# A change to a kernel

A Trainium2 kernel in Tile for eight cores. Each change is traced through the code before it is run; then its result is given, and at the end why.

## The inputs

From the reference program:

~~~python
kernel_name = 'mk_cond_resid_d4_seqx_r8_66fecd'
~~~

The reference program's inputs, by name, type and shape, before any split over the cores:

~~~text
x: bfloat16 [64, 32, 256]
cond_2048: bfloat16 [64, 256]
L0_cond_ada_w: bfloat16 [256, 1536]
L0_cond_ada_b: bfloat16 [1536]
L0_cond_qkv_w: bfloat16 [256, 6144]
L0_cond_qkv_b: bfloat16 [6144]
L0_cond_out_w: bfloat16 [2048, 256]
L0_cond_out_b: bfloat16 [256]
L0_cond_ffn_w1: bfloat16 [256, 1024]
L0_cond_ffn_b1: bfloat16 [1024]
L0_cond_ffn_w2: bfloat16 [1024, 256]
L0_cond_ffn_b2: bfloat16 [256]
L1_cond_W_ih: bfloat16 [256, 768]
L1_cond_W_hh: bfloat16 [256, 768]
L1_cond_b_ih: bfloat16 [768]
L1_cond_b_hh: bfloat16 [768]
L2_cond_rms_weight: bfloat16 [256]
L2_cond_Wk: bfloat16 [256, 256]
L2_cond_Wo: bfloat16 [256, 256]
L2_cond_ln_gamma: bfloat16 [256]
L2_cond_ln_beta: bfloat16 [256]
L3_cond_coupling: bfloat16 [256, 256]
L3_cond_bias: bfloat16 [256]
~~~

## The kernel

This version passes the check below.

~~~python
import math
import concourse.bass as bass
import concourse.tile as tile
from concourse import mybir
from concourse.masks import make_identity
F32 = mybir.dt.float32
BF16 = mybir.dt.bfloat16
ACT = mybir.ActivationFunctionType
ALU = mybir.AluOpType
AX = mybir.AxisListType
PE, DVE, ACTE, POOL = (mybir.EngineType.PE, mybir.EngineType.DVE, mybir.EngineType.Activation, mybir.EngineType.Pool)
DT = 0.01
A1 = 0.5 * DT
EPS_FHN = 0.08
ALPHA = 0.7
BETA = 0.8
CLAMP = 20.0
SHIFT = ALPHA / BETA
KAPPA = 0.5 * DT * EPS_FHN
A_ADA, A_QKV, A_OWN, A_END = 0, 12, 60, 76
R_OUT, R_F2, R_RMS, R_GAM, R_BET, R_L3B, R_C1, R_END = 0, 2, 4, 6, 8, 10, 12, 14
def input_shard_spec():
    return {"x": (("core_a", "core_b", "hbm"), None, None)}
def kernel(tc, ins, outs):
    nc = tc.nc
    out = outs[0]
    pid = nc.scalar.partition_id()
    with tc.sbuf_pool(name="const", bufs=1) as cp, tc.sbuf_pool(name="work", bufs=2) as wp:
        ident = cp.tile([128, 128], BF16, name="ident")
        make_identity(nc, ident[:])
        rowsA = cp.tile([A_END, 128], BF16, name="rowsA")
        rowsB = cp.tile([R_END, 128], BF16, name="rowsB")
        x_tok = cp.tile([128, 2, 256], BF16, name="x_tok")
        nc.sync.dma_start(out=x_tok[:], in_=ins["x"][:, :, :].rearrange("(g b) t d -> (b t) g d", g=2))
        nc.scalar.dma_start(out=rowsA[A_OWN:A_OWN + 16, :], in_=ins["cond_2048"][bass.ds(pid * 8, 8), :].rearrange("b (c p) -> (b c) p", p=128))
        nc.sync.dma_start(out=rowsA[A_ADA:A_ADA + 12, :], in_=ins["L0_cond_ada_b"][:].rearrange("(r p) -> r p", p=128))
        nc.sync.dma_start(out=rowsA[A_QKV:A_QKV + 48, :], in_=ins["L0_cond_qkv_b"][:].rearrange("(r p) -> r p", p=128))
        asrc = ins["L0_cond_ada_w"][:, :].rearrange("(k p) m -> p k m", p=128)
        ada_w1 = cp.tile([128, 2, 512], BF16, name="ada_w1")
        nc.sync.dma_start(out=ada_w1[:], in_=asrc[:, :, 0:512])
        qkv_w = [cp.tile([128, 2, 3, 512], BF16, name=f"qkv_w{i}") for i in range(4)]
        qsrc = ins["L0_cond_qkv_w"][:, :].rearrange("(k p) (w m) -> p k w m", p=128, w=3)
        for i in range(4):
            for w in (1, 0, 2):
                nc.sync.dma_start(out=qkv_w[i][:, :, w, :], in_=qsrc[:, :, w, i * 512:(i + 1) * 512])
        ada_w2 = cp.tile([128, 2, 1024], BF16, name="ada_w2")
        nc.sync.dma_start(out=ada_w2[:], in_=asrc[:, :, 512:1536])
        for row, key in ((R_OUT, "L0_cond_out_b"), (R_F2, "L0_cond_ffn_b2"), (R_RMS, "L2_cond_rms_weight"),
                         (R_GAM, "L2_cond_ln_gamma"), (R_BET, "L2_cond_ln_beta"), (R_L3B, "L3_cond_bias")):
            nc.sync.dma_start(out=rowsB[row:row + 2, :], in_=ins[key][:].rearrange("(r p) -> r p", p=128))
        nc.sync.dma_start(out=rowsB[R_C1:R_C1 + 2, :], in_=ins["cond_2048"][1, :].rearrange("(r p) -> r p", p=128))
        b1row = cp.tile([1, 1024], BF16, name="b1row")
        nc.sync.dma_start(out=b1row[:], in_=ins["L0_cond_ffn_b1"][:].unsqueeze(0))
        brz = cp.tile([2, 512], BF16, name="brz")
        bn = cp.tile([1, 2, 256], BF16, name="bn")
        for i, key in enumerate(("L1_cond_b_ih", "L1_cond_b_hh")):
            nc.sync.dma_start(out=brz[i:i + 1, :], in_=ins[key][0:512].unsqueeze(0))
            nc.sync.dma_start(out=bn[0:1, i, :], in_=ins[key][512:768].unsqueeze(0))
        wnat = cp.tile([128, 3, 2, 256], BF16, name="wnat")
        for j, key in enumerate(("L2_cond_Wk", "L2_cond_Wo", "L3_cond_coupling")):
            nc.sync.dma_start(out=wnat[:, j], in_=ins[key][:, :].rearrange("(k p) m -> p k m", p=128))
        out_w = cp.tile([128, 16, 256], BF16, name="out_w")
        nc.sync.dma_start(out=out_w[:], in_=ins["L0_cond_out_w"][:, :].rearrange("(h p) m -> p h m", p=128))
        w1 = cp.tile([128, 2, 1024], BF16, name="w1")
        nc.sync.dma_start(out=w1[:], in_=ins["L0_cond_ffn_w1"][:, :].rearrange("(k p) m -> p k m", p=128))
        w2 = cp.tile([128, 8, 256], BF16, name="w2")
        nc.sync.dma_start(out=w2[:], in_=ins["L0_cond_ffn_w2"][:, :].rearrange("(k p) m -> p k m", p=128))
        wih = cp.tile([128, 2, 768], BF16, name="wih")
        nc.sync.dma_start(out=wih[:], in_=ins["L1_cond_W_ih"][:, :].rearrange("(k p) m -> p k m", p=128))
        whh = cp.tile([128, 2, 768], BF16, name="whh")
        nc.sync.dma_start(out=whh[:], in_=ins["L1_cond_W_hh"][:, :].rearrange("(k p) m -> p k m", p=128))
        ones = cp.tile([128, 128], BF16, name="ones")
        nc.vector.memset(ones[:], 1.0)
        eps6 = cp.tile([128, 1], F32, name="eps6")
        nc.vector.memset(eps6[:], 1e-6)
        junk = cp.tile([128, 4], F32, name="junk")
        VA = cp.tile([128, A_END], F32, name="VA")
        V = cp.tile([128, R_END], F32, name="V")
        ada1 = cp.tile([128, 4, 8], F32, name="ada1")
        ada2 = cp.tile([128, 8, 8], F32, name="ada2")
        x1s = cp.tile([128, 2, 8, 32], F32, name="x1s")
        x1b = cp.tile([128, 2, 256], BF16, name="x1b")
        x2s = cp.tile([128, 2, 8, 32], F32, name="x2s")
        cown = VA[:, A_OWN:A_OWN + 16].rearrange("p (b c) -> p c b", c=2)
        def mm(o, l, r, start, stop):
            nc.tensor.matmul(o, l, r, start=start, stop=stop, skip_group_check=True)
        with tc.psum_pool(name="ps0", bufs=4) as pp, tc.psum_pool(name="ps0b", bufs=1) as pb, tc.sbuf_pool(name="l1", bufs=1) as gp, \
                tc.sbuf_pool(name="lw", bufs=3) as lw, tc.sbuf_pool(name="l0", bufs=1) as lp:
            def bank(dt=F32, n=512):
                return pp.tile([128, n], dt, name="bank", tag="bank")
            warm = bank()
            for i in range(18):
                mm(warm[:, :256], ones[:], ones[:].unsqueeze(1).broadcast_to([128, 2, 128]), True, True)
            xn = lp.tile([128, 2, 256], BF16, name="xn")
            mv = lp.tile([128, 2, 2], F32, name="mv")
            for g in range(2):
                st = wp.tile([128, 6], F32, name="st")
                nc.vector.bn_stats(st[:], x_tok[:, g, :])
                nc.vector.bn_aggr(mv[:, g, :], st[:])
            sd = lp.tile([128, 2], F32, name="sd")
            rstd = lp.tile([128, 2], F32, name="rstd")
            nc.scalar.activation(sd[:], mv[:, :, 1], ACT.Sqrt, bias=eps6[:], scale=1.0)
            nc.scalar.activation(junk[:, 0:2], sd[:], ACT.Exp, scale=-1.0)
            nc.vector.reciprocal(rstd[:], sd[:])
            for g in range(2):
                nc.vector.tensor_scalar(xn[:, g, :], x_tok[:, g, :], mv[:, g, 0:1], rstd[:, g:g + 1], ALU.subtract, ALU.mult)
            pv = bank(BF16, 1024)
            nc.tensor.transpose(pv[:, :A_END], rowsA[:], ident[:A_END, :A_END])
            condT = lp.tile([128, 2, 8], BF16, name="condT")
            nc.vector.tensor_copy(condT[:].rearrange("p c b -> p b c"), pv[:, A_OWN:A_OWN + 16].rearrange("p (b c) -> p b c", c=2))
            nc.vector.tensor_copy(VA[:], pv[:, :A_END])
            bvb = lp.tile([128, 16], BF16, name="bvb")
            nc.vector.tensor_copy(bvb[:], pv[:, A_QKV + 32:A_QKV + 48])
            def ada_mm(w, n):
                pa = bank()
                pav = pa[:, :n * 8].rearrange("p (m b) -> p m b", b=8)
                for m in range(n):
                    for k in range(2):
                        mm(pav[:, m, :], w[:, k, m * 128:(m + 1) * 128], condT[:, k, :], k == 0, k == 1)
                return pav
            def bc8(ap, n):
                return ap.unsqueeze(2).broadcast_to([128, n, 8])
            pav = ada_mm(ada_w1, 4)
            nc.vector.tensor_tensor(ada1[:, 0:2], pav[:, 0:2], bc8(VA[:, 0:2], 2), ALU.add)
            nc.vector.scalar_tensor_tensor(ada1[:, 2:4], pav[:, 2:4], 1.0, bc8(VA[:, 2:4], 2), ALU.add, ALU.add)
            pxn = [bank(BF16, 1024) for _ in range(2)]
            for c in range(2):
                for g in range(2):
                    nc.tensor.transpose(pxn[c][:, g * 128:(g + 1) * 128], xn[:, g, c * 128:(c + 1) * 128], ident[:])
            x1T = lp.tile([128, 2, 256], BF16, name="x1T")
            b32 = lambda ap: ap.unsqueeze(2).broadcast_to([128, 8, 32])
            t8 = lambda ap: ap.rearrange("p (b t) -> p b t", t=32)
            tmp = [lp.tile([128, 8, 32], F32, name=f"tmp{c}") for c in range(2)]
            for c in range(2):
                nc.vector.tensor_tensor(tmp[c][:], t8(pxn[c][:, 0:256]), b32(ada1[:, 2 + c, :]), ALU.mult)
            nc.gpsimd.tensor_tensor(t8(x1T[:, 0, :]), tmp[0][:], b32(ada1[:, 0, :]), ALU.add)
            nc.vector.tensor_tensor(t8(x1T[:, 1, :]), tmp[1][:], b32(ada1[:, 1, :]), ALU.add)
            for i in range(10):
                mm(warm[:, :256], ones[:], condT[:].rearrange("p c b -> p (c b)").unsqueeze(2).broadcast_to([128, 16, 16]), True, True)
            attnT = lp.tile([128, 16, 256], BF16, name="attnT")
            xT = lp.tile([128, 2, 256], F32, name="xT")
            sc = 128 ** -0.5
            def project(hg):
                W = qkv_w[hg]
                kT = wp.tile([128, 4, 256], BF16, name="kT")
                qT = wp.tile([128, 4, 256], BF16, name="qT")
                vv = wp.tile([128, 2, 512], BF16, name="vv")
                for w, dst in ((1, kT), (0, qT)):
                    for h2 in range(2):
                        pq = bank()
                        for j in range(2):
                            h = h2 * 2 + j
                            for k in range(2):
                                mm(pq[:, j * 256:(j + 1) * 256], W[:, k, w, h * 128:(h + 1) * 128], x1T[:, k, :], k == 0, k == 1)
                        o = dst[:, h2 * 2:h2 * 2 + 2, :]
                        if w == 1:
                            nc.scalar.copy(o.rearrange("p j n -> p (j n)"), pq[:])
                        else:
                            r = A_QKV + hg * 4 + h2 * 2
                            nc.vector.tensor_tensor(o, pq[:].rearrange("p (j n) -> p j n", j=2), VA[:, r:r + 2].unsqueeze(2).broadcast_to([128, 2, 256]), ALU.add)
                return kT, qT, vv
            def project_v(hg, vv):
                for g in range(2):
                    pq = bank()
                    for k in range(2):
                        mm(pq[:], x1T[:, k, g * 128:(g + 1) * 128], qkv_w[hg][:, k, 2, :], k == 0, k == 1)
                    nc.scalar.copy(vv[:, g, :], pq[:])
            def scores(hg, kT, qT):
                ps = bank()
                psv = ps[:, :256].rearrange("p (n t) -> p n t", t=32)
                for g in range(2):
                    for h in range(4):
                        for j in range(4):
                            tk = g * 128 + j * 32
                            mm(psv[32 * j:32 * j + 32, g * 4 + h, :], qT[:, h, tk:tk + 32], kT[:, h, tk:tk + 32], True, True)
                mx = wp.tile([128, 8], F32, name="mx")
                nc.vector.tensor_reduce(mx[:], psv, AX.X, ALU.max)
                sh = wp.tile([128, 8, 32], F32, name="sh")
                nc.vector.tensor_tensor(sh[:], psv, mx[:].unsqueeze(2).broadcast_to([128, 8, 32]), ALU.subtract)
                ex = wp.tile([128, 8, 32], F32, name="ex")
                nc.scalar.activation(ex[:], sh[:], ACT.Exp, scale=sc)
                sm = wp.tile([128, 8], F32, name="sm")
                nc.vector.tensor_reduce(sm[:], ex[:], AX.X, ALU.add)
                rs = wp.tile([128, 8], F32, name="rs")
                nc.vector.reciprocal(rs[:], sm[:])
                pr = wp.tile([128, 8, 32], BF16, name="pr")
                nc.vector.tensor_tensor(pr[:], ex[:], rs[:].unsqueeze(2).broadcast_to([128, 8, 32]), ALU.mult)
                pT = wp.tile([128, 256], BF16, name="pT")
                nc.vector.transpose(pT[:], pr[:].rearrange("p n t -> p (n t)"))
                return pT, ex
            def values(hg, vv, pT):
                po = [pb.tile([128, 512], F32, name=f"po{i}", tag=f"po{i}") for i in range(4)]
                for g in range(2):
                    for h in range(4):
                        for j in range(4):
                            n = g * 4 + h
                            mm(po[j][:, n * 32:n * 32 + 32], vv[32 * j:32 * j + 32, g, h * 128:(h + 1) * 128], pT[32 * j:32 * j + 32, n * 32:n * 32 + 32], True, True)
                for j in range(4):
                    src = po[j][:, :256].rearrange("p (g h t) -> p g h t", g=2, h=4)
                    dst = attnT[:, hg * 4:hg * 4 + 4, :].rearrange("p h (g j t) -> p g j h t", g=2, j=4)[:, :, j]
                    if j % 2 == 0:
                        nc.vector.tensor_copy(dst, src)
                    else:
                        nc.scalar.copy(dst, src)
            def project_out(hg, first, last):
                for g in range(2):
                    for m in range(2):
                        for h in range(4 * hg, 4 * hg + 4):
                            mm(py[:, m * 256 + g * 128:m * 256 + (g + 1) * 128], out_w[:, h, m * 128:(m + 1) * 128], attnT[:, h, g * 128:(g + 1) * 128],
                               first and h == 4 * hg and g == 0 and m == 0, last and h == 15)
            st_ = {}
            for hg in range(4):
                kT, qT, vv = project(hg)
                pT, ex = scores(hg, kT, qT)
                project_v(hg, vv)
                st_[hg] = (vv, pT)
                if hg > 0:
                    values(hg - 1, *st_[hg - 1])
                if hg == 1:
                    px = bank(BF16, 1024)
                    for c in range(2):
                        for g in range(2):
                            o = c * 256 + g * 128
                            nc.tensor.transpose(px[:, o:o + 128], x_tok[:, g, c * 128:(c + 1) * 128], ident[:])
                    nc.scalar.copy(xT[:].rearrange("p c k -> p (c k)"), px[:, :512])
                if hg == 3:
                    py = bank()
                    project_out(0, True, False)
                    project_out(1, False, False)
                    pvb = bank(BF16, 1024)
                    nc.tensor.transpose(pvb[:, :R_END], rowsB[:], ident[:R_END, :R_END])
                    nc.vector.tensor_copy(V[:], pvb[:, :R_END])
                    pav2 = ada_mm(ada_w2, 8)
                    nc.vector.tensor_tensor(ada2[:], pav2, bc8(VA[:, 4:12], 8), ALU.add)
                    nc.vector.tensor_scalar(ada2[:, 4:6], ada2[:, 4:6], 1.0, None, ALU.add)
                    pbv = bank()
                    for m in range(2):
                        for h in range(16):
                            mm(pbv[:, m:m + 1], out_w[:, h, m * 128:(m + 1) * 128], bvb[:, h:h + 1], h == 0, h == 15)
                    ob = lp.tile([128, 2], F32, name="ob")
                    nc.vector.tensor_tensor(ob[:], pbv[:, 0:2], V[:, R_OUT:R_OUT + 2], ALU.add)
                    og = lp.tile([128, 2, 8], F32, name="og")
                    nc.vector.tensor_tensor(og[:], ada2[:, 0:2], bc8(ob[:], 2), ALU.mult)
                    og2 = lp.tile([128, 2, 8], F32, name="og2")
                    nc.vector.tensor_tensor(og2[:], ada2[:, 6:8], bc8(V[:, R_F2:R_F2 + 2], 2), ALU.mult)
                    xg = lp.tile([128, 2, 8, 32], F32, name="xg")
                    xg2 = lp.tile([128, 2, 8, 32], F32, name="xg2")
                    b4 = lambda ap: ap.unsqueeze(3).broadcast_to([128, 2, 8, 32])
                    x4 = xT[:].rearrange("p c (b t) -> p c b t", t=32)
                    nc.gpsimd.tensor_tensor(xg[:], x4, b4(og[:]), ALU.add)
                    nc.gpsimd.tensor_tensor(xg2[:], x4, b4(og2[:]), ALU.add)
                    nc.gpsimd.tensor_tensor(xg2[:], xg2[:], xg[:], ALU.add)
                    project_out(2, False, False)
            values(3, *st_[3])
            nc.scalar.activation(junk[:, 2:4], ex[:, 0, 0:2], ACT.Sqrt)
            project_out(3, False, True)
            moff = lp.tile([128, 128], BF16, name="moff")
            nc.gpsimd.memset(moff[:], -1.0 / 256)
            mdiag = lp.tile([128, 128], BF16, name="mdiag")
            nc.gpsimd.tensor_tensor(mdiag[:], ident[:], moff[:], ALU.add)
            def half(ap, g):
                return ap.rearrange("p c (b t) -> p c b t", t=32)[:, :, 4 * g:4 * g + 4]
            def bh(ap, g):
                return ap[:, :, 4 * g:4 * g + 4].unsqueeze(3).broadcast_to([128, 2, 4, 32])
            def flat(t_):
                return t_[:].rearrange("p c b t -> p c (b t)")
            pr_ = pb.tile([128, 32, 2, 8], F32, name="pr_", tag="po0")
            pz_ = pb.tile([128, 32, 2, 8], F32, name="pz_", tag="po1")
            ph_ = [pb.tile([128, 16, 2, 8, 2], F32, name=f"ph{i}", tag=f"po{2 + i}") for i in range(2)]
            on32 = ones[0:2, 0:1].unsqueeze(2).broadcast_to([2, 8, 32])
            on16 = ones[0:1, 0:1].unsqueeze(2).broadcast_to([1, 8, 16])
            rzv = [(pr_[:, :, c, :].rearrange("p t b -> p b t"), c * 128) for c in range(2)] + \
                  [(pz_[:, :, c, :].rearrange("p t b -> p b t"), 256 + c * 128) for c in range(2)]
            nv = [(th, ph_[th][:, :, c, :, 1].rearrange("p t b -> p b t"), ph_[th][:, :, c, :, 0].rearrange("p t b -> p b t"), c)
                  for th in range(2) for c in range(2)]
            for i, (o, col) in enumerate(rzv):
                mm(o, brz[:, col:col + 128], on32, i % 2 == 0, False)
            for th, oi, oh, c in nv:
                mm(oi, bn[:, 0, c * 128:c * 128 + 128], on16, c == 0, False)
                mm(oh, bn[:, 1, c * 128:c * 128 + 128], on16, False, False)
            wb = pp.tile([128, 512], F32, name="wb", tag="bank")
            def keep_warm(n, src):
                for _ in range(n):
                    mm(wb[:, :256], ones[:], src, True, True)
            keep_warm(6, attnT[:, 15, :])
            hh = [{}, {}]
            for g in range(2):
                d = hh[g]
                t1 = lp.tile([128, 2, 4, 32], F32, name=f"t1_{g}")
                nc.vector.tensor_tensor(t1[:], half(py[:].rearrange("p (c n) -> p c n", c=2), g), bh(ada2[:, 0:2], g), ALU.mult)
                xrb = lp.tile([128, 2, 4, 32], BF16, name=f"xrb{g}")
                nc.vector.tensor_tensor(xrb[:], t1[:], xg[:, :, 4 * g:4 * g + 4], ALU.add)
                xx = lp.tile([128, 2, 4, 32], F32, name=f"xx{g}")
                nc.gpsimd.tensor_tensor(xx[:], t1[:], xg2[:, :, 4 * g:4 * g + 4], ALU.add)
                d.update(t1=t1, xrb=xrb, xx=xx)
            for g in range(2):
                d = hh[g]
                xrb = d["xrb"]
                pc = bank()
                pcv = pc[:, :256].rearrange("p (c n) -> p c n", c=2)
                for m in range(2):
                    mm(pcv[:, m], mdiag[:], flat(xrb)[:, m], m == 0, False)
                    mm(pcv[:, m], moff[:], flat(xrb)[:, 1 - m], False, True)
                keep_warm(3, xrb[:].rearrange("p c b t -> p (c b t)"))
                sq = lp.tile([128, 2, 128], BF16, name=f"sq{g}")
                nc.scalar.activation(sq[:], pcv, ACT.Square)
                d.update(pc=pc, sq=sq)
            for g in range(2):
                d = hh[g]
                pc, sq = d["pc"], d["sq"]
                for m in range(2):
                    mm(pc[:, 256:257], sq[:, m], ones[:, 0:1], False, m == 1)
                keep_warm(3, sq[:].rearrange("p c n -> p (c n)"))
                xs = lp.tile([128, 2, 4, 32], F32, name=f"xs{g}")
                nc.vector.tensor_tensor(xs[:], pc[:, :256].rearrange("p (c b t) -> p c b t", c=2, b=4), bh(ada2[:, 4:6], g), ALU.mult)
                sd2 = lp.tile([128, 1], F32, name=f"sd2{g}")
                nc.scalar.activation(sd2[:], pc[:, 256:257], ACT.Sqrt, bias=eps6[:], scale=1.0 / 256)
                rs2 = lp.tile([128, 1], F32, name=f"rs2{g}")
                nc.vector.reciprocal(rs2[:], sd2[:])
                dg = lp.tile([128, 128], BF16, name=f"dg{g}")
                nc.vector.tensor_scalar(dg[:], ident[:], rs2[:], None, ALU.mult)
                mm(pc[:, 384:512], ones[:], dg[:], False, True)
                keep_warm(4, dg[:].unsqueeze(1).broadcast_to([128, 2, 128]))
                t2 = lp.tile([128, 2, 4, 32], F32, name=f"t2_{g}")
                nc.vector.tensor_tensor(flat(t2), flat(xs), pc[:, 384:512].unsqueeze(1).broadcast_to([128, 2, 128]), ALU.mult)
                x2T = lp.tile([128, 2, 4, 32], BF16, name=f"x2T{g}")
                nc.vector.tensor_tensor(x2T[:], t2[:], bh(ada2[:, 2:4], g), ALU.add)
                d.update(x2T=x2T)
            for g in range(2):
                d = hh[g]
                gl = lp.tile([128, 8, 128], BF16, name=f"gl{g}")
                for m4 in range(2):
                    pf = bank()
                    for j in range(4):
                        m = m4 * 4 + j
                        o = pf[:, j * 128:(j + 1) * 128]
                        mm(o, b1row[:, m * 128:(m + 1) * 128], ones[0:1, :], j == 0, False)
                        for k in range(2):
                            mm(o, w1[:, k, m * 128:(m + 1) * 128], flat(d["x2T"])[:, k], False, k == 1)
                    nc.scalar.activation(gl[:, m4 * 4:m4 * 4 + 4].rearrange("p m n -> p (m n)"), pf[:], ACT.Gelu)
                d["gl"] = gl
            for g in range(2):
                d = hh[g]
                pf2 = bank()
                for m in range(2):
                    for k in range(8):
                        mm(pf2[:, m * 128:(m + 1) * 128], w2[:, k, m * 128:(m + 1) * 128], d["gl"][:, k], k == 0, k == 7)
                t3 = lp.tile([128, 2, 4, 32], F32, name=f"t3_{g}")
                nc.vector.tensor_tensor(t3[:], pf2[:, :256].rearrange("p (c b t) -> p c b t", c=2, b=4), bh(ada2[:, 6:8], g), ALU.mult)
                nc.vector.tensor_tensor(half(x1b[:], g), t3[:], d["xx"][:], ALU.add)
                nc.gpsimd.tensor_tensor(x1s[:, :, 4 * g:4 * g + 4], t3[:], d["xx"][:], ALU.add)
            ps_ = [pp.tile([128, 512], F32, name=f"ps{i}", tag="bank") for i in range(2)]
            lp = gp
            xv = x1b[:].rearrange("p c (b t) -> p c b t", t=32)
            for g in range(2):
                bs = slice(4 * g, 4 * g + 4)
                for o, col in rzv:
                    for k in range(2):
                        mm(o[:, bs], wih[:, k, col:col + 128], xv[:, k, bs], False, False)
                for th, oi, oh, c in nv:
                    for k in range(2):
                        mm(oi[:, bs], wih[:, k, 512 + c * 128:640 + c * 128], xv[:, k, bs, th * 16:th * 16 + 16], False, False)
            def scaled(name, src, v, shape):
                t_ = cp.tile(shape, BF16, name=name)
                nc.gpsimd.tensor_scalar(t_[:], src, v, None, ALU.mult)
                return t_
            def quad(name, c1, c3):
                q = cp.tile([128, 16, 4], F32, name=name)
                nc.vector.memset(q[:], 0.0)
                nc.vector.memset(q[:, :, 1], c1)
                nc.vector.memset(q[:, :, 3], c3)
                return q
            nident = scaled("nident", ident[:], -1.0, [128, 128])
            nident2 = scaled("nident2", ident[:], -2.0, [128, 128])
            n3ident = scaled("n3ident", ident[:], -3.0, [128, 128])
            n15ident = scaled("n15ident", ident[:], -1.5, [128, 128])
            third = 1.0 / 3.0
            qd1 = quad("qd1", A1 / 81.0, -A1 / 3.0)
            qd2 = quad("qd2", 2 * A1 / 81.0, -2 * A1 / 3.0)
            WMAX = A1 * (CLAMP ** 3 / 3.0 - CLAMP)
            KB = KAPPA * BETA
            wkT = cp.tile([128, 2, 256], BF16, name="wkT")
            wom = cp.tile([128, 2, 256], BF16, name="wom")
            wC = cp.tile([128, 2, 256], BF16, name="wC")
            wC2 = cp.tile([128, 2, 256], BF16, name="wC2")
            wC3 = cp.tile([128, 2, 256], BF16, name="wC3")
            wC6 = cp.tile([128, 2, 256], BF16, name="wC6")
            mrow = cp.tile([128, 2, 256], BF16, name="mrow")
            for k in range(2):
                nc.gpsimd.tensor_copy(mrow[:, k, k * 128:(k + 1) * 128], mdiag[:])
                nc.gpsimd.tensor_copy(mrow[:, k, (1 - k) * 128:(2 - k) * 128], moff[:])
            qkbc = cp.tile([128, 2, 128], BF16, name="qkbc")
            x2b = cp.tile([128, 2, 8, 32], BF16, name="x2b")
            blk = cp.tile([128, 2, 8, 8], F32, name="blk")
            blkb = cp.tile([128, 2, 8, 8], BF16, name="blkb")
            xb = cp.tile([128, 2, 8, 32], F32, name="xb")
            xe = cp.tile([128, 2, 8, 32], F32, name="xe")
            x3s = cp.tile([128, 2, 8, 32], F32, name="x3s")
            E = cp.tile([128, 2, 8, 32], F32, name="E")
            AE6 = cp.tile([128, 32, 16], F32, name="AE6")
            AE3b = cp.tile([128, 32, 16], BF16, name="AE3b")
            bsh = gp.tile([128, 2], F32, name="bsh")
            c16 = lambda ap: ap.rearrange("p (c b) -> p c b", c=2)
            rz = gp.tile([128, 32], F32, name="rz")
            nz = gp.tile([128, 32], F32, name="nz")
            nc.vector.memset(rz[:], 0.0)
            nc.vector.memset(nz[:], 0.0)
            hb = lw.tile([128, 32], BF16, name="hb")
            hf = lw.tile([128, 32], F32, name="hf")
            nc.vector.tensor_copy(hb[:, 1::2].rearrange("p (c b) -> p c b", c=2), cown)
            nc.vector.tensor_copy(hf[:, 1::2].rearrange("p (c b) -> p c b", c=2), cown)
            def new(name, dt=F32, bufs=None):
                return lw.tile([128, 16], dt, name=name, bufs=bufs) if bufs else lw.tile([128, 16], dt, name=name)
            def d3(ap):
                return ap.unsqueeze(2).broadcast_to([128, ap.shape[1], 3])
            def inj(i, w, src, start=False, which="ts"):
                if "t" in which:
                    mm(tb[i], w[:], src, start, True)
                if "s" in which:
                    mm(sb[i][:, :, 1:4], w[:], d3(src), start, True)
            def couple(i, w, T, which):
                for m in range(2):
                    for k in range(2):
                        l = w[:, k, m * 128:(m + 1) * 128]
                        r = T[:, k * 8:k * 8 + 8]
                        if which == "t":
                            mm(tb[i][:, m * 8:m * 8 + 8], l, r, False, True)
                        else:
                            mm(sb[i][:, m * 8:m * 8 + 8, 1:4], l, d3(r), False, True)
            def tanh(src):
                T = new("T", BF16, 6)
                nc.scalar.activation(T[:], src, ACT.Tanh, scale=third)
                return T
            def scan(src, q):
                w = lw.tile([128, 16, 4], BF16, name="w", bufs=6)
                nc.vector.tensor_tensor_scan(w[:].rearrange("p n w -> p (n w)"), q[:].rearrange("p n w -> p (n w)"), src.rearrange("p n w -> p (n w)"), 0.0, ALU.add, ALU.mult)
                return w
            def clip(name, src, lo, hi, dt=F32):
                o = new(name, dt)
                nc.vector.tensor_scalar(o[:], src, lo, hi, ALU.max, ALU.min)
                return o
            def stt(name, in0, s, in1, dt=F32):
                o = new(name, dt)
                nc.vector.scalar_tensor_tensor(o[:], in0, s, in1, ALU.mult, ALU.add)
                return o
            def ptt(name, a, b, op, dt=F32):
                o = new(name, dt)
                nc.gpsimd.tensor_tensor(o[:], a, b, op)
                return o
            def amul(name, src, v, dt=F32):
                o = new(name, dt)
                nc.scalar.mul(o[:], src, v)
                return o
            man = tc.manual_schedule(engines={PE, DVE, ACTE})
            man.__enter__()
            xc = None
            def centre(th, first):
                for m in range(2):
                    o = xc[m][:, :256].rearrange("p (b t) -> p b t", t=32)[:, :, th * 16:th * 16 + 16]
                    for k in range(2):
                        mm(o, mrow[:, k, m * 128:(m + 1) * 128], x2b[:, k, :, th * 16:th * 16 + 16], first and k == 0, False)
            N = 2
            P_LO, P_HI = 3 * A1 * (-CLAMP - SHIFT), 3 * A1 * (CLAMP - SHIFT)
            tb, sb = [None] * 3, [None] * 3
            def plain(i, pool, tag):
                b_ = pool.tile([128, 512], F32, name=f"TB{i}", tag=tag)
                tb[i] = b_[:, :16]
            def quads(i, pool, tag):
                b_ = pool.tile([128, 512], F32, name=f"SB{i}", tag=tag)
                nc.vector.memset(b_[:, :64], 0.0)
                sb[i] = b_[:, :64].rearrange("p (n w) -> p n w", w=4)
                return b_
            KQ = 2 * KAPPA * A1 / 3.0
            def pmuls():
                return [amul(f"pm{i}", P3[:], f) for i, f in enumerate(
                    (-(1 - KB), 2 * third * (1 - KB * (1 - KB)), 2 * third * (2 - KB), third * (1 - 2 * KB)))]
            def qmuls():
                return (stt("X3", Qc[:], -KB * KQ, pm[1][:]), stt("s2", Qc[:], KQ, pm[2][:]), stt("y", Qc[:], 0.5 * KQ, pm[3][:]))
            def stage(i, w, T, ws, order):
                for o in order.split():
                    if o[0] == "c":
                        couple(i, w, T, o[1])
                    else:
                        for m_, src in ws:
                            inj(i, m_, src, which=o[1])
            acc = None
            for t in range(32):
                th, tl = t // 16, t % 16
                hk = [hb[:, 16 * k + 1:16 * k + 16:2] for k in range(2)]
                for c in range(2):
                    for k in range(2):
                        mm(pr_[:, t, c, :], whh[:, k, c * 128:c * 128 + 128], hk[k], False, k == 1)
                for c in range(2):
                    for k in range(2):
                        mm(ph_[th][:, tl, c, :, 0], whh[:, k, 512 + c * 128:512 + c * 128 + 128], hk[k], False, k == 1)
                for c in range(2):
                    for k in range(2):
                        mm(pz_[:, t, c, :], whh[:, k, 256 + c * 128:256 + c * 128 + 128], hk[k], False, k == 1)
                nc.scalar.activation(rz[:, 1::2], pr_[:, t].rearrange("p c b -> p (c b)"), ACT.Sigmoid)
                zz = lw.tile([128, 16, 2], F32, name="zz")
                zt = lw.tile([128, 16], F32, name="zt")
                pzt = pz_[:, t].rearrange("p c b -> p (c b)")
                nc.scalar.activation(zt[:], pzt, ACT.Sigmoid)
                nc.scalar.activation(zz[:, :, 0], pzt, ACT.Sigmoid, scale=-1.0)
                so = ps_[t % 2][:, :32]
                nc.vector.tensor_tensor_scan(so, rz[:], ph_[th][:, tl].rearrange("p c b w -> p (c b w)"), 0.0, ALU.mult, ALU.add)
                nc.vector.tensor_tensor(zz[:, :, 1], zt[:], hf[:, 1::2], ALU.mult)
                nc.scalar.activation(nz[:, 1::2], so[:, 1::2], ACT.Tanh)
                hb = lw.tile([128, 32], BF16, name="hb")
                hf = lw.tile([128, 32], F32, name="hf")
                zzf = zz[:].rearrange("p n w -> p (n w)")
                nc.vector.tensor_tensor_scan(hb[:], nz[:], zzf, 0.0, ALU.mult, ALU.add)
                nc.vector.tensor_tensor_scan(hf[:], nz[:], zzf, 0.0, ALU.mult, ALU.add)
                hv = hf[:, 1::2].rearrange("p (c b) -> p c b", c=2)
                n = t // 4
                nc.gpsimd.tensor_tensor(x2s[:, :, :, t], x1s[:, :, :, t], hv, ALU.add)
                nc.gpsimd.tensor_tensor(x2b[:, :, :, t], x1s[:, :, :, t], hv, ALU.add)
                if t % 4 == 1:
                    acc = lw.tile([128, 2, 8], F32, name="acc")
                    nc.gpsimd.tensor_tensor(acc[:], x2s[:, :, :, t - 1], x2s[:, :, :, t], ALU.add)
                elif t % 4 == 2:
                    acc2 = lw.tile([128, 2, 8], F32, name="acc2")
                    nc.gpsimd.tensor_tensor(acc2[:], acc[:], x2s[:, :, :, t], ALU.add)
                    if t == 30:
                        acc3 = lw.tile([128, 2, 8], F32, name="acc3")
                        nc.gpsimd.tensor_tensor(acc3[:], acc2[:], x1s[:, :, :, 31], ALU.add)
                elif t % 4 == 3 and t < 31:
                    nc.gpsimd.tensor_tensor(blk[:, :, n], acc2[:], x2s[:, :, :, t], ALU.add)
                    nc.gpsimd.tensor_tensor(blkb[:, :, n], acc2[:], x2s[:, :, :, t], ALU.add)
                if t == 1:
                    qr = gp.tile([128, 2], BF16, name="qr")
                    nc.vector.tensor_tensor(qr[:], V[:, R_C1:R_C1 + 2], V[:, R_RMS:R_RMS + 2], ALU.mult)
                    nc.vector.tensor_scalar(bsh[:], V[:, R_L3B:R_L3B + 2], -SHIFT, None, ALU.add)
                    nc.vector.tensor_tensor(bsh[:], bsh[:], V[:, R_BET:R_BET + 2], ALU.add)
                if t == 2:
                    pqk = pp.tile([128, 512], F32, name="pqk", tag="bank")
                    for hc in range(2):
                        for k in range(2):
                            mm(pqk[:, hc:hc + 1], wnat[:, 0, k, hc * 128:(hc + 1) * 128], qr[:, k:k + 1], hc + k == 0, k == 1)
                    nc.vector.tensor_copy(qkbc[:], pqk[:, 0:2].unsqueeze(2).broadcast_to([128, 2, 128]))
                if 3 <= t < 7 or t == 8 or t == 10:
                    i, c = ((0, 0), (0, 1), (1, 0), (1, 1), None, (2, 0), None, (2, 1))[t - 3]
                    if i == 1:
                        pw = pp.tile([128, 512], F32, name="pw", tag="bank")
                        for k in range(2):
                            mm(pw[:, :256], wnat[:, 1, k, c * 128:(c + 1) * 128], mrow[:, k, :], k == 0, k == 1)
                    else:
                        pw = pp.tile([128, 1024], BF16, name="pw", tag="bank")
                        for k in range(2):
                            nc.tensor.transpose(pw[:, k * 128:(k + 1) * 128], wnat[:, i, k, c * 128:(c + 1) * 128], ident[:])
                    if i < 2:
                        nc.scalar.copy((wkT, wom)[i][:, c, :], pw[:, :256])
                    else:
                        nc.scalar.mul(wC[:, c, :], pw[:, :256], A1)
                if t == 9 or t == 11:
                    c = (t - 9) // 2
                    nc.scalar.mul(wC3[:, c, :], pw[:, :256], 3 * A1)
                if t in (12, 14):
                    a_, b_ = ((wC2, wC), (wC6, wC3))[(t - 12) // 2]
                    for c in range(2):
                        nc.gpsimd.tensor_scalar(a_[:, c, :], b_[:, c, :], 2.0, None, ALU.mult)
                if t == 18:
                    xc = [pp.tile([128, 512], F32, name=f"xc{m}", tag="bank") for m in range(2)]
                    centre(0, True)
                if t == 20:
                    q0 = new("q0")
                    nc.vector.tensor_scalar(c16(q0[:]), cown, 3.0, None, ALU.mult)
                    P3 = new("P3")
                    nc.vector.tensor_scalar(c16(P3[:]), cown, 3 * A1, -3 * A1 * SHIFT, ALU.mult, ALU.add)
                    quads(N, pb, "po2")
                    T1 = tanh(q0[:])
                if t == 21:
                    q0h = new("q0h", BF16)
                    nc.vector.tensor_copy(q0h[:], q0[:])
                    q0l = new("q0l", BF16)
                    nc.vector.tensor_tensor(q0l[:], q0[:], q0h[:], ALU.subtract)
                    p1b = amul("p1b", P3[:], 1.0, BF16)
                    pm = pmuls()
                if t == 22:
                    inj(N, ident, q0h[:], start=True, which="s")
                    inj(N, ident, q0l[:], which="s")
                if t == 23:
                    w1 = scan(sb[N], qd1)
                if t == 24:
                    qh = clip("qh", sb[N][:, :, 1], -3 * CLAMP, 3 * CLAMP, BF16)
                    w1c = clip("w1c", w1[:, :, 3], -WMAX, WMAX, BF16)
                if t == 25:
                    Qc = clip("Qc", sb[N][:, :, 1], -3 * CLAMP, 3 * CLAMP)
                    X3, s2, y = qmuls()
            nc.scalar.activation(junk[:, 0:1], nz[:, 1:2], ACT.Sqrt, scale=0.0)
            nc.vector.tensor_tensor(blkb[:, :, 7], acc3[:], hv, ALU.add)
            nc.gpsimd.tensor_tensor(blk[:, :, 7], acc3[:], hv, ALU.add)
            bb = lambda k: blkb[:, k].rearrange("p n b -> p (n b)")
            pk = pb.tile([128, 512], F32, name="pk", tag="po0")
            psc = pb.tile([128, 512], F32, name="psc", tag="po1")
            for m in range(2):
                for k in range(2):
                    mm(pk[:, m * 64:(m + 1) * 64], wkT[:, k, m * 128:(m + 1) * 128], bb(k), m + k == 0, k == 1)
            for k in range(2):
                mm(psc[:, :64], qkbc[:, k, :], bb(k), k == 0, k == 1)
            k2 = gp.tile([128, 2, 64], BF16, name="k2")
            nc.scalar.activation(k2[:].rearrange("p m n -> p (m n)"), pk[:, :128], ACT.Square)
            pms = pb.tile([128, 512], F32, name="pms", tag="po0")
            for m in range(2):
                mm(pms[:, :64], ones[:], k2[:, m, :], m == 0, m == 1)
            rms = gp.tile([128, 64], F32, name="rms")
            nc.scalar.activation(rms[:], pms[:, :64], ACT.Sqrt, bias=eps6[:], scale=1.0 / 256)
            nc.scalar.activation(junk[:, 1:2], rms[:, 0:1], ACT.Exp, scale=0.0)
            centre(1, False)
            rr = gp.tile([128, 64], F32, name="rr")
            nc.vector.reciprocal(rr[:], rms[:])
            scs = gp.tile([128, 8, 8], F32, name="scs")
            nc.vector.tensor_tensor(scs[:].rearrange("p n b -> p (n b)"), psc[:, :64], rr[:], ALU.mult)
            mx = gp.tile([128, 8], F32, name="mx2")
            nc.vector.tensor_reduce(mx[:], scs[:].rearrange("p n b -> p b n"), AX.X, ALU.max)
            sh = gp.tile([128, 8, 8], F32, name="sh2")
            nc.vector.tensor_tensor(sh[:], scs[:], mx[:].unsqueeze(1).broadcast_to([128, 8, 8]), ALU.subtract)
            ex = gp.tile([128, 8, 8], F32, name="ex2")
            nc.scalar.activation(ex[:], sh[:], ACT.Exp)
            for m in range(2):
                nc.gpsimd.tensor_scalar(xe[:, m], x2s[:, m], bsh[:, m:m + 1], None, ALU.add)
            for m in range(2):
                nc.gpsimd.tensor_scalar(xb[:, m], x2s[:, m], V[:, R_BET + m:R_BET + m + 1], None, ALU.add)
            def send(t0, n, engs):
                h = (n + 15) // 16
                k = n // h
                mine = lw.tile([128, h, 256], BF16, name=f"mine{t0}", bufs=1)
                every = lw.tile([128, 8, h, 256], BF16, name=f"every{t0}", bufs=1)
                for i in range(h):
                    for c in range(2):
                        nc.tensor.transpose(pt[:k * 8, (i * 2 + c) * 128:(i * 2 + c + 1) * 128],
                                            OT[t0 + i * k][:, c].rearrange("p b t -> p (b t)"), ident[:])
                nc.vector.tensor_copy(mine[:k * 8].rearrange("p h d -> p (h d)"), pt[:k * 8, :h * 256])
                with tc.collective(replica_groups=[list(range(8))], shared_outs=[every[:k * 8]], sems=1) as cc:
                    (recv,) = cc.sems
                    cc.remote_dma_broadcast_einops(every[:k * 8], mine[:k * 8], remote_sem=recv, repeat="R p h f -> S p R h f")
                    cc.wait_inc(recv, 16, acquire=[every[:k * 8]])
                ov = out[:, :, :].rearrange("(r b) t d -> b t r d", r=8)
                for i in range(h):
                    for b in range(8):
                        engs[b % len(engs)].dma_start(out=ov[b, t0 + i * k:t0 + (i + 1) * k], in_=every[b * k:(b + 1) * k, :, i, :])
            OT = {t0: gp.tile([128, 2, 8, k], BF16, name=f"OT{t0}") for t0, k in ((0, 12), (12, 12), (24, 8))}
            def ot(t):
                t0 = t // 12 * 12
                return OT[t0][:, :, :, t - t0]
            TAIL = 24
            nc.scalar.activation(junk[:, 2:3], ex[:, 0, 0:1], ACT.Sqrt, scale=0.0)
            plain(0, pp, "bank")
            quads(0, pb, "po0")
            plain(2, pp, "bank")
            inj(0, ident, qh[:], start=True)
            couple(0, wC3, T1, "t")
            couple(0, wC3, T1, "s")
            inj(0, nident, p1b[:])
            inj(0, n3ident, w1c[:])
            wbk = gp.tile([128, 2, 8, 8], F32, name="wbk")
            nc.vector.tensor_tensor(wbk[:], blk[:], ex[:].unsqueeze(1).broadcast_to([128, 2, 8, 8]), ALU.mult)
            sm = gp.tile([128, 8], F32, name="sm2")
            nc.vector.tensor_reduce(sm[:], ex[:].rearrange("p n b -> p b n"), AX.X, ALU.add)
            at = gp.tile([128, 2, 8], F32, name="at")
            nc.vector.tensor_reduce(at[:], wbk[:].rearrange("p c n b -> p c b n"), AX.X, ALU.add)
            rs = gp.tile([128, 8], F32, name="rs2")
            nc.vector.reciprocal(rs[:], sm[:])
            atb = gp.tile([128, 2, 8], BF16, name="atb")
            nc.vector.tensor_tensor(atb[:], at[:], rs[:].unsqueeze(1).broadcast_to([128, 2, 8]), ALU.mult)
            for m in range(2):
                o = xc[m][:, :256].rearrange("p (b t) -> p b t", t=32)
                for k in range(2):
                    mm(o, wom[:, k, m * 128:(m + 1) * 128], atb[:, k, :].unsqueeze(2).broadcast_to([128, 8, 32]), False, k == 1)
            sq = gp.tile([128, 2, 256], BF16, name="sq2")
            yg = gp.tile([128, 2, 256], F32, name="yg")
            plain(1, pb, "po1")
            sb1 = quads(1, pb, "po3")
            for m in range(2):
                nc.scalar.activation(sq[:, m], xc[m][:, :256], ACT.Square)
                nc.vector.tensor_scalar(yg[:, m], xc[m][:, :256], V[:, R_GAM + m:R_GAM + m + 1], None, ALU.mult)
            for m in range(2):
                for g in range(2):
                    mm(sb1[:, 128 + g:129 + g], sq[:, m, g * 128:(g + 1) * 128], ones[:, 0:1], m + g == 0, m == 1)
            sd = gp.tile([128, 2], F32, name="sd3")
            nc.scalar.activation(sd[:], sb1[:, 128:130], ACT.Sqrt, bias=eps6[:], scale=1.0 / 256)
            nc.scalar.activation(junk[:, 3:4], sd[:, 0:1], ACT.Tanh, scale=0.0)
            rsd = gp.tile([128, 2], F32, name="rsd")
            nc.vector.reciprocal(rsd[:], sd[:])
            dg = gp.tile([128, 2, 128], BF16, name="dg3")
            pd = pp.tile([128, 512], F32, name="pd", tag="bank")
            for g in range(2):
                nc.vector.tensor_scalar(dg[:, g], ident[:], rsd[:, g:g + 1], None, ALU.mult)
                mm(pd[:, g * 128:(g + 1) * 128], ones[:], dg[:, g], g == 0, True)
            yn = gp.tile([128, 2, 8, 32], F32, name="yn")
            pdv = pd[:, :256].rearrange("p (b t) -> p b t", t=32)
            ygv = yg[:].rearrange("p c (b t) -> p c b t", t=32)
            ev = E[:].rearrange("p c b t -> p t c b")
            def ae(dst, f, t0, t1, eng):
                o = dst[:, t0:t1].rearrange("p t (c b) -> p t c b", c=2)
                if eng is nc.scalar:
                    nc.scalar.mul(o, ev[:, t0:t1], f * A1)
                else:
                    eng.tensor_scalar(o, ev[:, t0:t1], f * A1, None, ALU.mult)
            def drive(t0, t1, eng):
                n = t1 - t0
                nc.vector.tensor_tensor(yn[:, :, :, t0:t1], ygv[:, :, :, t0:t1], pdv[:, :, t0:t1].unsqueeze(1).broadcast_to([128, 2, 8, n]), ALU.mult)
                eng.tensor_tensor(E[:, :, :, t0:t1], yn[:, :, :, t0:t1], xe[:, :, :, t0:t1], ALU.add)
            def outx(t0, t1):
                nc.gpsimd.tensor_tensor(x3s[:, :, :, t0:t1], yn[:, :, :, t0:t1], xb[:, :, :, t0:t1], ALU.add)
            def spread(t):
                if t == 1:
                    ae(AE3b, 3.0, 4, 16, nc.scalar)
                    outx(0, 16)
                if t == 2:
                    ae(AE6, 6.0, 4, 16, nc.scalar)
                if t == 4:
                    ae(AE3b, 3.0, 16, 32, nc.scalar)
                if t == 5:
                    ae(AE6, 6.0, 16, 32, nc.scalar)
                    outx(16, 32)
            drive(0, 4, nc.vector)
            ae(AE3b, 3.0, 0, 4, nc.vector)
            ae(AE6, 6.0, 0, 4, nc.vector)
            inj(0, ident, AE3b[:, 0])
            pt = pp.tile([128, 1024], BF16, name="pt", tag="bank")
            ORDER = ("", "ct wt cs ws", "ct cs wt ws", "cs ct ws wt")
            inj(1, ident, AE3b[:, 0], start=True)
            for t in range(32):
                last = t == 31
                if t > 0:
                    T1 = tanh(tb[N])
                    w1 = scan(sb[N], qd1)
                    pm = pmuls()
                    qh = clip("qh", sb[N][:, :, 1], -3 * CLAMP, 3 * CLAMP, BF16)
                    w1c = clip("w1c", w1[:, :, 3], -WMAX, WMAX, BF16)
                    Qc = clip("Qc", sb[N][:, :, 1], -3 * CLAMP, 3 * CLAMP)
                    stage(0, wC3, T1, ((ident, qh[:]),), "ct cs wt ws")
                    inj(0, n3ident, w1c[:])
                u6f = ptt("u6f", Qc[:], AE6[:, t], ALU.add)
                u6h = ptt("u6h", Qc[:], AE6[:, t], ALU.add, BF16)
                u6l = ptt("u6l", u6f[:], u6h[:], ALU.subtract)
                V3 = stt("V3", Qc[:], 1 - 1.5 * KQ, pm[0][:], BF16)
                if t > 0:
                    X3 = stt("X3", Qc[:], -KB * KQ, pm[1][:])
                spread(t)
                inj(N, nident, w1c[:], start=True)
                inj(1, ident, V3[:])
                T2 = tanh(tb[0])
                w2 = scan(sb[0], qd1)
                G4 = stt("G4", X3[:], -3.0, u6f[:])
                if t > 0:
                    s2 = stt("s2", Qc[:], KQ, pm[2][:])
                m2 = ptt("m2", u6l[:], s2[:], ALU.subtract)
                V4 = stt("V4", sb[0][:, :, 1], -3 * KQ, G4[:], BF16)
                pp3 = stt("pp3", sb[0][:, :, 1], KQ, X3[:])
                if t > 0:
                    y = stt("y", Qc[:], 0.5 * KQ, pm[3][:])
                    qf = amul("qf", Qc[:], third)
                    nc.gpsimd.tensor_tensor(ot(t - 1), c16(qf[:]), x3s[:, :, :, t - 1], ALU.add)
                T12 = stt("T12", T2[:], 2.0, T1[:])
                v2 = stt("v2", pp3[:], 1 - KB * (1 - KB), y[:])
                stage(1, wC3, T2, ((n3ident, w2[:, :, 3]),), ORDER[1])
                inj(N, ident, u6h[:])
                inj(N, nident2, w2[:, :, 3])
                inj(0, ident, V4[:], start=True)
                if t == 0:
                    drive(4, 16, nc.gpsimd)
                if t == 2:
                    drive(16, 32, nc.gpsimd)
                if t == TAIL:
                    send(0, TAIL, [nc.sync])
                T3 = tanh(tb[1])
                cs = stt("cs", pp3[:], -(1 - KB), m2[:])
                w3 = scan(sb[1], qd2)
                T123 = stt("T123", T3[:], 2.0, T12[:], BF16)
                S = stt("S", sb[1][:, :, 1], -KQ, cs[:], BF16)
                v3 = stt("v3", sb[1][:, :, 1], KQ * (1 - KB), v2[:])
                stage(0, wC6, T3, ((n3ident, w3[:, :, 3]),), ORDER[2])
                couple(N, wC, T123, "t")
                couple(N, wC, T123, "s")
                inj(N, nident, w3[:, :, 3])
                inj(N, ident, S[:])
                T4 = tanh(tb[0])
                w4 = scan(sb[0], qd1)
                if not last:
                    pn = stt("pn", sb[0][:, :, 1], 0.5 * KQ, v3[:])
                    P3 = clip("P3", pn[:], P_LO, P_HI)
                    p1b = clip("p1b", pn[:], P_LO, P_HI, BF16)
                stage(N, wC, T4, ((nident, w4[:, :, 3]),), ORDER[3])
                if not last:
                    inj(0, ident, AE3b[:, t + 1], start=True)
                    inj(1, ident, AE3b[:, t + 1], start=True)
                    inj(0, nident, p1b[:])
            Qc = clip("Qc", sb[N][:, :, 1], -3 * CLAMP, 3 * CLAMP)
            nc.vector.scalar_tensor_tensor(ot(31), c16(Qc[:]), third, x3s[:, :, :, 31], ALU.mult, ALU.add)
            send(TAIL, 32 - TAIL, [nc.sync, nc.scalar])
            man.__exit__(None, None, None)
~~~

## The check

Each version is built for the chip and then run in the instruction-level simulator with its race detector on. The run must end, and the outputs must be finite and agree with the reference within bounds. A version can fail by a data race, a semaphore race, a deadlock, NaN or inf, wrong values, a read of memory that it has not written, or a refusal by the build. The simulator fills memory that was never written with NaN and refuses most reads of bytes that still belong to an earlier tile. Tile gives a tile its slot at its first write; tiles of one tag take their slots in the order in which the code first writes them, while other ready work may be reordered; a deadlock over slots is found when the kernel is built.

## Change 1, to the kernel above

~~~diff
--- before.py
+++ after.py
@@ -732,6 +732,7 @@
                     Qc = clip("Qc", sb[N][:, :, 1], -3 * CLAMP, 3 * CLAMP)
                     stage(0, wC3, T1, ((ident, qh[:]),), "ct cs wt ws")
                     inj(0, n3ident, w1c[:])
+                T1h = amul("T1h", T1[:], 0.5)
                 u6f = ptt("u6f", Qc[:], AE6[:, t], ALU.add)
                 u6h = ptt("u6h", Qc[:], AE6[:, t], ALU.add, BF16)
                 u6l = ptt("u6l", u6f[:], u6h[:], ALU.subtract)
@@ -742,6 +743,7 @@
                 inj(N, nident, w1c[:], start=True)
                 inj(1, ident, V3[:])
                 T2 = tanh(tb[0])
+                T12 = ptt("T12", T1h[:], T2[:], ALU.add)
                 w2 = scan(sb[0], qd1)
                 G4 = stt("G4", X3[:], -3.0, u6f[:])
                 if t > 0:
@@ -751,10 +753,6 @@
                 pp3 = stt("pp3", sb[0][:, :, 1], KQ, X3[:])
                 if t > 0:
                     y = stt("y", Qc[:], 0.5 * KQ, pm[3][:])
-                    qf = amul("qf", Qc[:], third)
-                    nc.gpsimd.tensor_tensor(ot(t - 1), c16(qf[:]), x3s[:, :, :, t - 1], ALU.add)
-                T12 = stt("T12", T2[:], 2.0, T1[:])
-                v2 = stt("v2", pp3[:], 1 - KB * (1 - KB), y[:])
                 stage(1, wC3, T2, ((n3ident, w2[:, :, 3]),), ORDER[1])
                 inj(N, ident, u6h[:])
                 inj(N, nident2, w2[:, :, 3])
@@ -763,19 +761,23 @@
                     drive(4, 16, nc.gpsimd)
                 if t == 2:
                     drive(16, 32, nc.gpsimd)
-                if t == TAIL:
-                    send(0, TAIL, [nc.sync])
                 T3 = tanh(tb[1])
+                T123 = ptt("T123", T12[:], T3[:], ALU.add, BF16)
+                if t > 0:
+                    qf = amul("qf", Qc[:], third)
+                    nc.gpsimd.tensor_tensor(ot(t - 1), c16(qf[:]), x3s[:, :, :, t - 1], ALU.add)
+                w3 = scan(sb[1], qd2)
                 cs = stt("cs", pp3[:], -(1 - KB), m2[:])
-                w3 = scan(sb[1], qd2)
-                T123 = stt("T123", T3[:], 2.0, T12[:], BF16)
+                v2 = stt("v2", pp3[:], 1 - KB * (1 - KB), y[:])
                 S = stt("S", sb[1][:, :, 1], -KQ, cs[:], BF16)
                 v3 = stt("v3", sb[1][:, :, 1], KQ * (1 - KB), v2[:])
                 stage(0, wC6, T3, ((n3ident, w3[:, :, 3]),), ORDER[2])
-                couple(N, wC, T123, "t")
-                couple(N, wC, T123, "s")
+                couple(N, wC2, T123, "t")
+                couple(N, wC2, T123, "s")
                 inj(N, nident, w3[:, :, 3])
                 inj(N, ident, S[:])
+                if t == TAIL:
+                    send(0, TAIL, [nc.sync])
                 T4 = tanh(tb[0])
                 w4 = scan(sb[0], qd1)
                 if not last:
~~~

### Trace

1. The hunks in order.
 - Hunk 1 adds `T1h = amul("T1h", T1[:], 0.5)`: ACT, new `lw` tag, fp32 [128,16], 3 slots.
 - Hunk 2 adds `T12 = ptt("T12", T1h[:], T2[:], ALU.add)` on Pool.
 - Hunk 3 removes the `qf`/`ot(t - 1)` pair, the DVE `T12` and `v2` from their old place.
 - Hunk 4 makes `T123` a Pool add and puts `qf` and the `ot` write after `T3`. `w3` now precedes `cs`, and `v2` follows `cs`. `couple(N, ...)` takes `wC2`, and `send(0, TAIL, ...)` moves behind `inj(N, ident, S[:])`.

2. Algebra. The old sum was T12 = 2·T2 + T1 and T123 = 2·T3 + T12, multiplied by `wC`, giving wC·(T1 + 2T2 + 2T3). The new one is T12 = T1/2 + T2 and T123 = T1/2 + T2 + T3, multiplied by `wC2`. If wC2 = 2·wC, the products agree. Halving and doubling are powers of two, so the bf16 rounding of T123 keeps its relative size.

3. Is `wC2` really filled with 2·wC? `wC[:, 0]` is written at GRU t=8 and `wC[:, 1]` at t=10, both by `nc.scalar.mul(wC[:, c, :], pw[:, :256], A1)`. At t=12 the pair is `(wC2, wC)`, and Pool runs `tensor_scalar(a_[:, c, :], b_[:, c, :], 2.0, ...)` for c = 0 and 1. All 512 columns per partition are written, long before the RK loop, and no later line rebinds `wC2`. Python's `w2` is rebound by the scan, but `wC2` is another name. The factor matches step 2.

4. Operand legality. `T1h`, `T2`, `T12` and `T3` are all `lw` tiles in SBUF, so Pool touches no PSUM. The shapes are all [128,16]. Inputs mix fp32 and bf16, while output is fp32 or bf16; the arithmetic is the ordinary fp32 elementwise path. `T1h` on ACT reads bf16 and writes fp32 in SBUF. These are adds of two inputs, not accumulations.

5. First trip, t=0. `T1` comes from `tanh(q0[:])` at GRU t=20; `Qc`, `X3`, `s2` and `y` come from t=25 and `pm` from t=21. `v2` reads `pp3`, just written, and that `y`. The guarded `qf` is skipped. Every name has a writer.

6. Slots. Tag `T` has 6 buffers and four tiles per trip. T1's last Pool-side use moved to the earlier `T1h`, T2 is held until Pool's `T12`, and T3 until `T123` and the couple. In trip t=1 the seventh allocation waits on tiles one trip old, whose readers are already ahead in the chain. `T1h` and `T12` have 3 slots and one tile each per trip. `y`, `pp3` and `Qc` are read a few lines later, still before their next writes. No slot waits on a later instruction.

7. Could the moved order make a cycle across engines? ACT order is T1, pm, T1h, T2, T3, qf, T4. T3 needs `tb[1]`, filled by `stage(1, ...)`, which needs T2 and w2, not T12. T123 needs T3 and T12, both upstream; PE waits for it in `couple(N, ...)`, after `stage(0, wC6, T3, ...)`. T4 needs only `tb[0]`, completed by that stage. DVE's `w3`, `cs`, `v2`, `S`, `v3` depend on `sb[1]`, `pp3`, `m2` and `y`. The graph goes forward only.

8. PSUM reuse: `inj(0, ident, V4[:], start=True)` clears `tb[0]` and `sb[0]`. Their readers T2, w2, V4 and pp3 all precede it; the moved `v2` reads `pp3` in SBUF. `inj(N, nident, w1c[:], start=True)` still opens the N group ahead of the `wC2` couple, and Tile orders same-bank accesses.

9. `send` at t=24: h = 2, k = 12, reading OT[0] and OT[12], times 0 to 23. `ot(23)` is written at t=24 from `qf`, after T3, and `send` is traced later, so the transposes carry that dependency. Does Pool's `wait_inc` block something the send needs? T123 of t=24 is upstream of the transposes through PE order, and the `ot(23)` write is upstream too; neither depends on the receive. All eight cores run the same sequence, each issuing its broadcast before its wait. The later Pool ops, those of t=25 onward, are not needed by any peer's first broadcast. The DMA sources and `every` tiles are unchanged.

10. The last trip, t=31, writes `ot(30)` after T3, and `ot(31)` follows the loop before the second `send`. `pt` is its own bank, and its first copy to `mine0` precedes the second set of transposes. Growth is 192 bytes per partition, small.

11. Weighing: nothing found fails. The riskiest new access is PE's read of `wC2` with Pool-written `T123`; it is closed by the t=12 doubling and the `T1h` halving, with Tile supplying the waits. The forecast is a pass.

Verdict before the run: it passes the check (chance of passing: 91 in 100).

### Result

The version passed the check.

## Why change 1 passed

A near version produced NaN or inf:

~~~text
concourse.bass_interp.WorkerFailure: Worker process crashed during simulation: 1 (exit code 1), 2 (exit code 1), 3 (exit code 1), 4 (exit code 1), 5 (exit code 1), 6 (exit code 1), 7 (exit code 1), 8 (exit code 1)
Worker 1 raised bass_rust.NonfiniteError: pt_2246 has 2048 nan elements, 4.166666666666666%
(The other workers' errors are in this exception's `raised`, and on stderr.)
~~~

From that version to this one:

~~~diff
--- before.py
+++ after.py
@@ -762,6 +762,4 @@
                 if t == 2:
                     drive(16, 32, nc.gpsimd)
-                if t == TAIL:
-                    send(0, TAIL, [nc.sync])
                 T3 = tanh(tb[1])
                 T123 = ptt("T123", T12[:], T3[:], ALU.add, BF16)
@@ -779,4 +777,6 @@
                 inj(N, nident, w3[:, :, 3])
                 inj(N, ident, S[:])
+                if t == TAIL:
+                    send(0, TAIL, [nc.sync])
                 T4 = tanh(tb[0])
                 w4 = scan(sb[0], qd1)
~~~

The change moves the `ot(t - 1)` write from before the first `send` to after `T3 = tanh(tb[1])`. At t=24 that write fills `ot(23)`, which is time index 11 of `OT[12]`. `send(0, TAIL, [nc.sync])` transposes `OT[0]` and `OT[12]`, so it must be traced after this write. It is kept right by `if t == TAIL:` now standing after `inj(N, ident, S[:])`.

The near version kept the `send` before `T3`, hence before the `nc.gpsimd.tensor_tensor(ot(t - 1), ...)` line. Tile takes dependencies in the order of the code, so the transposes read one time step nobody had written; the simulator fills that with NaN.

The message fits exactly. `send` has h=2 and k=12, so `pt` is used as 96 rows by 512 columns, 49152 elements. Index 11 gives 8 rows (one per b) by 256 columns, 2048 elements, and 2048/49152 is 1/24, or 4.1667%.

The deciding rule, an order of write before read, comes from the code together with the simulator's NaN fill.

The `T123` rewrite holds because `wC2` is doubled from `wC` in the arm `if t in (12, 14)`, while `T1h` halves `T1`. What a chip would read from the unwritten bytes was not run.

The trace in hindsight. The forecast was right. Step 9 decided it: it noted that `ot(23)` is written at t=24 and that `send` is traced later. The closing step named the `wC2` read as the riskiest access instead, though the move of `send` past the `ot` write was the sharper one.

Step 6 is false in "T1's last Pool-side use moved to the earlier `T1h`": `T1h` is `nc.scalar.mul` on ACT, and the old reader `T12 = stt(...)` ran on DVE. It is also incomplete in "T2 is held until Pool's `T12`": `stage(1, wC3, T2, ...)` has PE read `T2` too, and is traced after `T12`.

Step 9 rests on a false premise in "Does Pool's `wait_inc` block something the send needs?": `cc.wait_inc` executes nothing and holds no engine by default, so there is no Pool wait at that call; this core's later accesses to `every` wait for the count of 16. The order it gives, broadcast before wait, is the order of the code.

The result settles the doubts about slots and a cycle for the simulator and the build.

To carry over. When a write into a staging tile is moved later within a loop body, check every conditional reader of that tile in the same trip, such as a `send` at one value of t, and confirm it is still traced after the last index it reads is written.
